# Progress signalling for the spectral product loop: products counted directly on one semaphore, with the PSUM release and the GpSimd hand-off rebased on that count

A Trainium2 kernel in raw Bass, reviewed for correctness before it was run.

## The reference

~~~python
import numpy as np
import jax
import jax.numpy as jnp
def _softmax(x, axis=-1):
    return jax.nn.softmax(x, axis=axis)
def _gelu(x):
    return jax.nn.gelu(x, approximate=True)
def _silu(x):
    return jax.nn.silu(x)
def _sigmoid(x):
    return jax.nn.sigmoid(x)
def _layernorm(x, axis=-1, eps=1e-05):
    m = jnp.mean(x, axis=axis, keepdims=True)
    v = jnp.var(x, axis=axis, keepdims=True)
    return (x - m) / jnp.sqrt(v + eps)
def _scatter_add(tgt, idx, src, axis=0):
    return tgt.at[idx].add(src)
def _segment_sum(src, seg, n):
    return jax.ops.segment_sum(src, seg, n)
kernel_name = 'mk_lm_tower_d2_tok_ids256_r4_230e69'
def setup_inputs(seed: int=0):
    np.random.seed(seed)
    _w = jnp.asarray
    def _rec_inputs():
        import jax
        import jax.numpy as jnp
        _rk = jax.random.key(seed)
        x = jax.random.randint(jax.random.fold_in(_rk, 1), (2, 1024), 0, 50257, jnp.int32)
        return x
    x = _rec_inputs()
    def _L0_tok_setup():
        import jax, jax.numpy as jnp
        import numpy as np
        VOCAB = 50257
        DIM = 64
        def _positional_table(seq_len, dim, dtype=jnp.float32):
            pos = jnp.arange(seq_len, dtype=dtype)[:, None]
            d = jnp.arange(dim)
            exponent = (d - d % 2).astype(dtype) / dim
            inv_freq = jnp.power(jnp.asarray(10000.0, dtype), -exponent)
            angle = pos * inv_freq
            return jnp.where(d % 2 == 0, jnp.sin(angle), jnp.cos(angle))
        key = jax.random.key(seed)
        k1, k2 = jax.random.split(key)
        x = jax.random.randint(k1, (32, 1024), 0, VOCAB)
        W = jax.random.normal(k2, (VOCAB, DIM), dtype=jnp.float32)
        return {'x': x, 'W': W}
    _L0_tok_all = _L0_tok_setup()
    _L0_tok_in = {k: v for k, v in _L0_tok_all.items() if k in ('W',)}
    del _L0_tok_all
    def _L0_attn_setup():
        import jax, jax.numpy as jnp
        import numpy as np
        NUM_HEADS = 8
        key = jax.random.key(seed)
        ks = jax.random.split(key, 5)
        B, N, C = (8, 4096, 64)
        x = jax.random.normal(ks[0], (B, N, C), dtype=jnp.float32)
        Wq = jax.random.normal(ks[1], (C, C), dtype=jnp.float32) * 0.02
        Wkv = jax.random.normal(ks[2], (2 * C, C), dtype=jnp.float32) * 0.02
        Wproj = jax.random.normal(ks[3], (C, C), dtype=jnp.float32) * 0.02
        bproj = jnp.zeros((C,), dtype=jnp.float32)
        return {'x': x, 'Wq': Wq, 'Wkv': Wkv, 'Wproj': Wproj, 'bproj': bproj}
    _L0_attn_all = _L0_attn_setup()
    _L0_attn_in = {k: v for k, v in _L0_attn_all.items() if k in ('Wq', 'Wkv', 'Wproj', 'bproj')}
    del _L0_attn_all
    def _L0_ffn_setup():
        import jax, jax.numpy as jnp
        import numpy as np
        B, T, C = (64, 96, 64)
        NH, NKV = (4, 2)
        HD = C // NH
        NREP = NH // NKV
        NE, TOPK = (8, 2)
        HID = int(8 / 3 * C)
        EPS_RMS = 1e-06
        def _rope_tables(t_len):
            inv_freq = 1.0 / 10000.0 ** (np.arange(0, HD, 2, dtype=np.float32) / HD)
            t = np.arange(t_len, dtype=np.float32)
            freqs = np.outer(t, inv_freq)
            emb = np.concatenate([freqs, freqs], axis=-1)
            return (jnp.asarray(np.cos(emb)), jnp.asarray(np.sin(emb)))
        def _rotate_half(x):
            h = x.shape[-1] // 2
            return jnp.concatenate([-x[..., h:], x[..., :h]], axis=-1)
        def _rmsnorm(v, w):
            return v * jax.lax.rsqrt(jnp.mean(v * v, axis=-1, keepdims=True) + EPS_RMS) * w
        key = jax.random.key(seed)
        ks = jax.random.split(key, 10)
        s = lambda k, shape: jax.random.normal(k, shape, jnp.float32) * 0.02
        return {'x': jax.random.normal(ks[0], (B, T, C), jnp.float32), 'ln1_w': jnp.ones((C,), jnp.float32), 'ln2_w': jnp.ones((C,), jnp.float32), 'wq': s(ks[1], (NH * HD, C)), 'wk': s(ks[2], (NKV * HD, C)), 'wv': s(ks[3], (NKV * HD, C)), 'wo': s(ks[4], (C, C)), 'router_w': s(ks[5], (NE, C)), 'w1': s(ks[6], (NE, HID, C)), 'w2': s(ks[7], (NE, C, HID)), 'w3': s(ks[8], (NE, HID, C))}
    _L0_ffn_all = _L0_ffn_setup()
    _L0_ffn_in = {k: v for k, v in _L0_ffn_all.items() if k in ('ln1_w', 'ln2_w', 'wq', 'wk', 'wv', 'wo', 'router_w', 'w1', 'w2', 'w3')}
    del _L0_ffn_all
    def _L1_attn_setup():
        import jax, jax.numpy as jnp
        import numpy as np
        B, N, E, H = (4, 1024, 64, 8)
        EXP = 3
        D1 = EXP * E // H * H
        HD = D1 // H
        RPE = int(min(E / 8, 32))
        LAYERS = 3
        EPS = 1e-08
        def _srms(x, d):
            rms = jnp.linalg.norm(x, axis=-1, keepdims=True) * d ** (-0.5)
            return x / (rms + EPS)
        def _rpe(idx, pos_w, pos_b, rpe_lw, rpe_lb, out_w, out_b):
            h = idx @ pos_w.T + pos_b
            for i in range(LAYERS):
                h = jax.nn.relu(_srms(h, RPE)) @ rpe_lw[i].T + rpe_lb[i]
            return jax.nn.relu(_srms(h, RPE)) @ out_w.T + out_b
        key = jax.random.key(seed)
        ks = jax.random.split(key, 9)
        s = lambda k, shape, fan: jax.random.normal(k, shape, jnp.float32) * fan ** (-0.5)
        return {'x': jax.random.normal(ks[0], (B, N, E), jnp.float32), 'u_w': s(ks[1], (D1, E), E), 'u_b': jnp.zeros((D1,), jnp.float32), 'v_w': s(ks[2], (D1, E), E), 'v_b': jnp.zeros((D1,), jnp.float32), 'o_w': s(ks[3], (E, D1), D1), 'o_b': jnp.zeros((E,), jnp.float32), 't_w': s(ks[4], (E, E), E), 't_b': jnp.zeros((E,), jnp.float32), 'pos_w': s(ks[5], (RPE, 1), 1), 'pos_b': jnp.zeros((RPE,), jnp.float32), 'rpe_lw': s(ks[6], (LAYERS, RPE, RPE), RPE), 'rpe_lb': jnp.zeros((LAYERS, RPE), jnp.float32), 'out_w': s(ks[7], (H * HD, RPE), RPE), 'out_b': jnp.zeros((H * HD,), jnp.float32)}
    _L1_attn_all = _L1_attn_setup()
    _L1_attn_in = {k: v for k, v in _L1_attn_all.items() if k in ('u_w', 'u_b', 'v_w', 'v_b', 'o_w', 'o_b', 't_w', 't_b', 'pos_w', 'pos_b', 'rpe_lw', 'rpe_lb', 'out_w', 'out_b')}
    del _L1_attn_all
    def _L1_ffn_setup():
        import jax, jax.numpy as jnp
        import numpy as np
        IN_CH = 64
        OUT_CH = 64
        key = jax.random.key(seed)
        kx, kw, kb = jax.random.split(key, 3)
        x = jax.random.normal(kx, (8, 1024, IN_CH), dtype=jnp.float32)
        bound = 1.0 / np.sqrt(IN_CH)
        weight = jax.random.uniform(kw, (OUT_CH, IN_CH), dtype=jnp.float32, minval=-bound, maxval=bound)
        bias = jax.random.uniform(kb, (OUT_CH,), dtype=jnp.float32, minval=-bound, maxval=bound)
        return {'x': x, 'weight': weight, 'bias': bias}
    _L1_ffn_all = _L1_ffn_setup()
    _L1_ffn_in = {k: v for k, v in _L1_ffn_all.items() if k in ('weight', 'bias')}
    del _L1_ffn_all
    return {'x': x, 'L0_tok_W': _L0_tok_in['W'], 'L0_attn_Wq': _L0_attn_in['Wq'], 'L0_attn_Wkv': _L0_attn_in['Wkv'], 'L0_attn_Wproj': _L0_attn_in['Wproj'], 'L0_attn_bproj': _L0_attn_in['bproj'], 'L0_ffn_ln1_w': _L0_ffn_in['ln1_w'], 'L0_ffn_ln2_w': _L0_ffn_in['ln2_w'], 'L0_ffn_wq': _L0_ffn_in['wq'], 'L0_ffn_wk': _L0_ffn_in['wk'], 'L0_ffn_wv': _L0_ffn_in['wv'], 'L0_ffn_wo': _L0_ffn_in['wo'], 'L0_ffn_router_w': _L0_ffn_in['router_w'], 'L0_ffn_w1': _L0_ffn_in['w1'], 'L0_ffn_w2': _L0_ffn_in['w2'], 'L0_ffn_w3': _L0_ffn_in['w3'], 'L1_attn_u_w': _L1_attn_in['u_w'], 'L1_attn_u_b': _L1_attn_in['u_b'], 'L1_attn_v_w': _L1_attn_in['v_w'], 'L1_attn_v_b': _L1_attn_in['v_b'], 'L1_attn_o_w': _L1_attn_in['o_w'], 'L1_attn_o_b': _L1_attn_in['o_b'], 'L1_attn_t_w': _L1_attn_in['t_w'], 'L1_attn_t_b': _L1_attn_in['t_b'], 'L1_attn_pos_w': _L1_attn_in['pos_w'], 'L1_attn_pos_b': _L1_attn_in['pos_b'], 'L1_attn_rpe_lw': _L1_attn_in['rpe_lw'], 'L1_attn_rpe_lb': _L1_attn_in['rpe_lb'], 'L1_attn_out_w': _L1_attn_in['out_w'], 'L1_attn_out_b': _L1_attn_in['out_b'], 'L1_ffn_weight': _L1_ffn_in['weight'], 'L1_ffn_bias': _L1_ffn_in['bias']}
def reference(x, L0_tok_W, L0_attn_Wq, L0_attn_Wkv, L0_attn_Wproj, L0_attn_bproj, L0_ffn_ln1_w, L0_ffn_ln2_w, L0_ffn_wq, L0_ffn_wk, L0_ffn_wv, L0_ffn_wo, L0_ffn_router_w, L0_ffn_w1, L0_ffn_w2, L0_ffn_w3, L1_attn_u_w, L1_attn_u_b, L1_attn_v_w, L1_attn_v_b, L1_attn_o_w, L1_attn_o_b, L1_attn_t_w, L1_attn_t_b, L1_attn_pos_w, L1_attn_pos_b, L1_attn_rpe_lw, L1_attn_rpe_lb, L1_attn_out_w, L1_attn_out_b, L1_ffn_weight, L1_ffn_bias):
    import jax
    import jax.numpy as jnp
    def _L0_tok_ref(x, W):
        import jax, jax.numpy as jnp
        import numpy as np
        VOCAB = 50257
        DIM = 64
        def _positional_table(seq_len, dim, dtype=jnp.float32):
            pos = jnp.arange(seq_len, dtype=dtype)[:, None]
            d = jnp.arange(dim)
            exponent = (d - d % 2).astype(dtype) / dim
            inv_freq = jnp.power(jnp.asarray(10000.0, dtype), -exponent)
            angle = pos * inv_freq
            return jnp.where(d % 2 == 0, jnp.sin(angle), jnp.cos(angle))
        seq_len = x.shape[1]
        pe = _positional_table(seq_len, W.shape[1], W.dtype)
        return W[x] + pe[None, :, :]
    def _L0_attn_ref(x, Wq, Wkv, Wproj, bproj):
        import jax, jax.numpy as jnp
        import numpy as np
        NUM_HEADS = 8
        B, N, C = x.shape
        h = NUM_HEADS
        d = C // h
        q = jnp.einsum('bnc,oc->bno', x, Wq).reshape(B, N, h, d).transpose(0, 2, 1, 3)
        kv = jnp.einsum('bnc,oc->bno', x, Wkv).reshape(B, N, 2, h, d)
        k = kv[:, :, 0].transpose(0, 2, 1, 3)
        v = kv[:, :, 1].transpose(0, 2, 1, 3)
        q = jax.nn.elu(q) + 1.0
        k = jax.nn.elu(k) + 1.0
        k_sum = k.sum(axis=2)
        D_inv = 1.0 / jnp.maximum(jnp.einsum('bhnd,bhd->bhn', q, k_sum), 1e-06)
        context = jnp.einsum('bhnd,bhne->bhde', k, v)
        attn = jnp.einsum('bhnd,bhde->bhne', q, context) * D_inv[..., None]
        out = attn.transpose(0, 2, 1, 3).reshape(B, N, C)
        out = jnp.einsum('bnc,oc->bno', out, Wproj) + bproj
        return out
    def _L0_ffn_ref(x, ln1_w, ln2_w, wq, wk, wv, wo, router_w, w1, w2, w3):
        import jax, jax.numpy as jnp
        import numpy as np
        B, T, C = (64, 96, 64)
        NH, NKV = (4, 2)
        HD = C // NH
        NREP = NH // NKV
        NE, TOPK = (8, 2)
        HID = int(8 / 3 * C)
        EPS_RMS = 1e-06
        def _rope_tables(t_len):
            inv_freq = 1.0 / 10000.0 ** (np.arange(0, HD, 2, dtype=np.float32) / HD)
            t = np.arange(t_len, dtype=np.float32)
            freqs = np.outer(t, inv_freq)
            emb = np.concatenate([freqs, freqs], axis=-1)
            return (jnp.asarray(np.cos(emb)), jnp.asarray(np.sin(emb)))
        def _rotate_half(x):
            h = x.shape[-1] // 2
            return jnp.concatenate([-x[..., h:], x[..., :h]], axis=-1)
        def _rmsnorm(v, w):
            return v * jax.lax.rsqrt(jnp.mean(v * v, axis=-1, keepdims=True) + EPS_RMS) * w
        Bx, Tx, Cx = x.shape
        h = _rmsnorm(x, ln1_w)
        q = (h @ wq.T).reshape(Bx, Tx, NH, HD).transpose(0, 2, 1, 3)
        k = (h @ wk.T).reshape(Bx, Tx, NKV, HD).transpose(0, 2, 1, 3)
        v = (h @ wv.T).reshape(Bx, Tx, NKV, HD).transpose(0, 2, 1, 3)
        cos, sin = _rope_tables(Tx)
        cos, sin = (cos[None, None], sin[None, None])
        q = q * cos + _rotate_half(q) * sin
        k = k * cos + _rotate_half(k) * sin
        k = jnp.repeat(k, NREP, axis=1)
        v = jnp.repeat(v, NREP, axis=1)
        scores = jnp.einsum('bhtd,bhsd->bhts', q, k) / jnp.sqrt(jnp.float32(HD))
        causal = jnp.tril(jnp.ones((Tx, Tx), dtype=bool))
        scores = jnp.where(causal[None, None], scores, jnp.float32(-1e+30))
        att = jax.nn.softmax(scores, axis=-1)
        y = jnp.einsum('bhts,bhsd->bhtd', att, v).transpose(0, 2, 1, 3).reshape(Bx, Tx, Cx)
        x = x + y @ wo.T
        flat = _rmsnorm(x, ln2_w).reshape(-1, Cx)
        probs = jax.nn.softmax(flat @ router_w.T, axis=-1)
        tp, ti = jax.lax.top_k(probs, TOPK)
        tp = tp / (jnp.sum(tp, axis=-1, keepdims=True) + 1e-09)
        weights = jnp.sum(tp[..., None] * jax.nn.one_hot(ti, NE, dtype=flat.dtype), axis=1)
        out = jnp.zeros_like(flat)
        for e in range(NE):
            hh = jax.nn.silu(flat @ w1[e].T) * (flat @ w3[e].T)
            out = out + weights[:, e:e + 1] * (hh @ w2[e].T)
        return x + out.reshape(Bx, Tx, Cx)
    def _L1_attn_ref(x, u_w, u_b, v_w, v_b, o_w, o_b, t_w, t_b, pos_w, pos_b, rpe_lw, rpe_lb, out_w, out_b):
        import jax, jax.numpy as jnp
        import numpy as np
        B, N, E, H = (4, 1024, 64, 8)
        EXP = 3
        D1 = EXP * E // H * H
        HD = D1 // H
        RPE = int(min(E / 8, 32))
        LAYERS = 3
        EPS = 1e-08
        def _srms(x, d):
            rms = jnp.linalg.norm(x, axis=-1, keepdims=True) * d ** (-0.5)
            return x / (rms + EPS)
        def _rpe(idx, pos_w, pos_b, rpe_lw, rpe_lb, out_w, out_b):
            h = idx @ pos_w.T + pos_b
            for i in range(LAYERS):
                h = jax.nn.relu(_srms(h, RPE)) @ rpe_lw[i].T + rpe_lb[i]
            return jax.nn.relu(_srms(h, RPE)) @ out_w.T + out_b
        b, n, _ = x.shape
        u = jax.nn.silu(x @ u_w.T + u_b)
        v = jax.nn.silu(x @ v_w.T + v_b)
        v = v.reshape(b, n, H, HD).transpose(0, 2, 1, 3)
        pos_idx = jnp.arange(1, n, dtype=jnp.float32)
        idx = jnp.concatenate([jnp.zeros((1,), jnp.float32), pos_idx, jnp.zeros((1,), jnp.float32), -pos_idx[::-1]])[:, None]
        a = _rpe(idx, pos_w, pos_b, rpe_lw, rpe_lb, out_w, out_b)
        a = a.reshape(2 * n, H, HD).transpose(1, 0, 2)
        yf = jnp.fft.rfft(v, 2 * n, axis=-2)
        af = jnp.fft.rfft(a, 2 * n, axis=-2)[None]
        out = jnp.fft.irfft(af * yf, 2 * n, axis=-2)[:, :, :n, :]
        out = out.transpose(0, 2, 1, 3).reshape(b, n, D1)
        out = u * out @ o_w.T + o_b
        x_r = jax.nn.silu(_srms((x - out) @ t_w.T + t_b, D1))
        return x + x_r
    def _L1_ffn_ref(x, weight, bias):
        import jax, jax.numpy as jnp
        import numpy as np
        IN_CH = 64
        OUT_CH = 64
        return jnp.einsum('bsi,oi->bso', x, weight) + bias
    h = _L0_tok_ref(x, L0_tok_W)
    h = h + _L0_attn_ref(_layernorm(h, axis=-1), L0_attn_Wq, L0_attn_Wkv, L0_attn_Wproj, L0_attn_bproj)
    h = h + _L0_ffn_ref(_layernorm(h, axis=-1), L0_ffn_ln1_w, L0_ffn_ln2_w, L0_ffn_wq, L0_ffn_wk, L0_ffn_wv, L0_ffn_wo, L0_ffn_router_w, L0_ffn_w1, L0_ffn_w2, L0_ffn_w3)
    h = h + _L1_attn_ref(_layernorm(h, axis=-1), L1_attn_u_w, L1_attn_u_b, L1_attn_v_w, L1_attn_v_b, L1_attn_o_w, L1_attn_o_b, L1_attn_t_w, L1_attn_t_b, L1_attn_pos_w, L1_attn_pos_b, L1_attn_rpe_lw, L1_attn_rpe_lb, L1_attn_out_w, L1_attn_out_b)
    h = h + _L1_ffn_ref(_layernorm(h, axis=-1), L1_ffn_weight, L1_ffn_bias)
    return h
_drawn_inputs = setup_inputs
def setup_inputs(seed=0):
    import zlib
    import numpy as np
    out = dict(_drawn_inputs(seed))
    spreads = {'L0_attn_bproj': (0.0, 0.1),
     'L0_ffn_ln1_w': (1.0, 0.6),
     'L0_ffn_ln2_w': (1.0, 0.6),
     'L1_attn_u_b': (0.0, 0.376),
     'L1_attn_v_b': (0.0, 0.1),
     'L1_attn_o_b': (0.0, 2.0),
     'L1_attn_t_b': (0.0, 2.0),
     'L1_attn_pos_b': (0.0, 2.0),
     'L1_attn_rpe_lb': (0.0, 0.589),
     'L1_attn_out_b': (0.0, 0.441)}
    factors = {'L0_attn_Wq': 8.0,
     'L0_attn_Wkv': 8.0,
     'L0_attn_Wproj': 7.379,
     'L0_ffn_wq': 8.0,
     'L0_ffn_wk': 8.0,
     'L0_ffn_wv': 8.0,
     'L0_ffn_wo': 8.0,
     'L0_ffn_router_w': 8.0,
     'L0_ffn_w1': 8.0,
     'L0_ffn_w2': 8.0,
     'L0_ffn_w3': 8.0,
     'L1_ffn_bias': 4.926}
    for name, (base, spread) in spreads.items():
        noise = np.random.default_rng([zlib.crc32(name.encode()), seed]).standard_normal(out[name].shape)
        drawn = base * np.exp(spread * noise) if base else spread * noise
        out[name] = jnp.asarray(drawn.astype(out[name].dtype))
    for name, factor in factors.items():
        out[name] = (out[name] * factor).astype(out[name].dtype)
    return out
~~~

## The kernel before

This version passed the check below.

Parts that the change does not touch are left out, as marked.

~~~python
from contextlib import ExitStack
import numpy as np
import concourse.bass as bass
from concourse import mybir
F32 = mybir.dt.float32
F32R = mybir.dt.float32r
BF16 = mybir.dt.bfloat16
I32 = mybir.dt.int32
ALU = mybir.AluOpType
ACT = mybir.ActivationFunctionType
AXX = mybir.AxisListType.X
P = 128
B, N, C = 2, 1024, 64
NT = N // P
H1 = 8
NH, NKV, HD = 4, 2, 16
NE, HID = 8, 170
NPAIR = NE // 2
REM = HID - P
D1 = 192
R = 8
LAYERS = 3
L = N // 2
NB = N // L
NW = 3
WINDOW = {(0, 0): 0, (0, 1): 1, (1, 0): 2, (1, 1): 0}
NU = L // 2 // P
NM = L // P
NK = L // P
CONSTANTS = {n: i + 1 for i, n in enumerate(("geo_zero", "geo_ones", "va1_ones", "va2_zero", "va2_ones", "wst_zero",
                                             "wpc_zero", "k_ones"))}
NORMS = {"var1": 1, "var2": 2, "msq2": 3, "var2b": 4, "var3": 5, "var3b": 6, "var4": 7,
         "std1": 1, "std2": 2, "rms2": 3, "rms2b": 4, "std3": 5, "rms3b": 6, "std4": 7}
EARLY_AF = 7
GR = R + 1
NEG = -1.0e30
TERMS_Q = [0, 0, 0, 1, 1, 2]
TERMS_K = [0, 1, 2, 0, 1, 0]
MROW = 16 * len(TERMS_Q)
KROWS = MROW + 3
TOPK_OFF = float(NE)
LAG = 4
GSLOTS = LAG + 1
ALL_PAIRS = 4 * NPAIR
DOWNS = {(n, n3): [] for n in range(ALL_PAIRS) for n3 in range(3)}
for _n in range(LAG, ALL_PAIRS):
    if _n < 2 * LAG:
        DOWNS[_n, 1] += [m for m in (2 * (_n - LAG) - 1,) if m >= 0]
        DOWNS[_n, 2] += [2 * (_n - LAG)]
    else:
        DOWNS[_n, 2] += [_n - 1]
DOWNS[ALL_PAIRS - 1, 2].append(ALL_PAIRS - 1)
ROW_CHUNKS = [(hh, i, c) for hh in range(NH) for i in range(NT) for c in range(i // 4 + 1)]
EARLY = 12
WIDE = len(ROW_CHUNKS) + EARLY
def row_bank(n):
    return n % 6 if n < WIDE else n % 2
def row_free(n):
    return n - 5 if n < WIDE + 2 else n - 1
def col_heads(j):
    return [(hh,) for hh in range(NH)] if j < 4 else [(0, 1), (2, 3)]
COL_STEPS = [(j, heads) for j in range(NT) for heads in col_heads(j)]
def col_steps(b, j):
    return b * len(COL_STEPS) + sum(len(col_heads(i)) for i in range(j + 1))
WCOLS = {}
_at = 0
for _n, _w in (("q1", P), ("kv1", 2 * P), ("proj1", P), ("q2", P), ("q2r", P), ("k2", 64), ("k2r", 64), ("v2", 64),
               ("wo2", P), ("v3", 2 * D1), ("u3", 2 * D1), ("o3", 3 * P), ("t3", P), ("w4", P),
               ("bproj", P), ("ub", 2 * D1), ("vb", 2 * D1), ("ob", P), ("tb", P), ("b4", P), ("ln2", P),
               ("ln1", 1), ("mask_c", P), ("mask_k", 16), ("eidx", P), ("enum", P)):
    WCOLS[_n] = (_at, _at + _w)
    _at += _w
WTOT = _at
RCOLS = {}
_at = 0
for _n, _w in (("lag", 2 * P), ("ones", P), ("l0", P), ("l1", P), ("l2", P), ("pw", 1), ("pb", 1), ("b0", 1), ("b1", 1),
               ("b2", 1), ("outw", NW * D1), ("alt", NM * 2)):
    RCOLS[_n] = (_at, _at + _w)
    _at += _w
RTOT = _at
ECOLS = {}
_at = 0
for _n, _w in (("w1", 12 * P), ("w3", 12 * P), ("rt", 8), ("w2m", NE * 64), ("w2r", NPAIR * P), ("ii", 64)):
    ECOLS[_n] = (_at, _at + _w)
    _at += _w
ETOT = _at
NSPLIT = ECOLS["rt"][1]
def spread(v, dim, n):
    v = v.unsqueeze(dim)
    shape = list(v.shape)
    shape[dim] = n
    return v.broadcast_to(shape)
def build(nc, idx, emb, pe, wpack, rpack, epack, ident, bfc, rope, tm, tu, tk, scr_q, scr_k, out):
    with ExitStack() as ctx:
        def sb(name, shape, dt=F32):
            return ctx.enter_context(nc.sbuf_tensor(name, shape, dt))
        def sem(name):
            return ctx.enter_context(nc.semaphore(name))
        ps = ctx.enter_context(nc.psum_tensor("ps", [P, 8, 512], F32))
# ... lines 100 to 106 left out
        tu_s = sb("tu_s", [P, 2, NU, L])
        tk_s = sb("tk_s", [P, 2, NK, L // 2])
        h = sb("h", [P, NT, B, C])
        xc = sb("xc", [P, NT, B, C])
# ... lines 111 to 152 left out
        zacc = (xc[:].rearrange("p j b c -> p (j b c)"), sq[:].rearrange("p j b c -> p (j b c)"))
        us, vs, osp, prd = plan(arena, ([NT, 384], F32), ([NT, 384], F32), ([NB * NK, 2, 384], F32), ([4, 2, 384], F32))
        _, yT3 = plan(arena, ([NT, 384], F32), ([NT, 3, P], F32))
        gt2 = sb("gt2", [P, P])
        af = sb("af", [P, NK, 2, NW, D1])
        afx = sb("afx", [P, 2, NW, D1])
        cbd = sb("cbd", [P, 144])
# ... lines 160 to 166 left out
        with ExitStack() as experts:
            e_hi, e_lo, xs = (experts.enter_context(nc.sbuf_tensor(n, sh, F32R)) for n, sh in (
# ... lines 169 to 173 left out
        kr = kr_[0:64]
        veo, y3, ssum = plan(share, ([2, NB, NU, 384], F32), ([2, 384], F32), ([2 * NB, 2, 384], F32))
        ld_idx, ld_pe, ld_rp, ld_id, ld_w, ld_bf, ld_rope, ld_m, ld_e, ld_u, ld_k = (
            sem(n) for n in ("ld_idx", "ld_pe", "ld_rp", "ld_id", "ld_w", "ld_bf", "ld_rope", "ld_m", "ld_e", "ld_u", "ld_k"))
# ... lines 178 to 220 left out
            for b in range(B):
                sp.wait_ge(S("max_pieces"), b + 1)
                for pc in range(3):
                    sp.dma_start(qst[MROW + pc:MROW + pc + 1, b * NH:(b + 1) * NH, :],
                                 mrow[:, pc, :]).then_inc(S("max_rows"), 16)
            for a in range(2):
                sp.wait_ge(S("final"), a + 1)
                sp.dma_start(out[:, a * 512:(a + 1) * 512],
                             sq[:, 4 * a:4 * a + 4].rearrange("p j b c -> p (j b c)")).then_inc(S("stored"), 16)
            sp.wait_ge(S("stored"), 32)
        @block.gpsimd
        def _(pool):
            def step(ins):
                chain[0] += 1
                ins.then_inc(pool_chain, 1)
                pool.wait_ge(pool_chain, chain[0])
            chain = [0]
            pool.wait_ge(ld_idx, 16)
            for j in range(NT):
                for b in range(B):
                    n = j * B + b
                    nc.gpsimd.indirect_dma_start(
                        xc[:, j, b, :], None, emb,
                        bass.IndirectOffsetOnAxis(ap=idx_s[:, n:n + 1], axis=0)).then_inc(gathered[j // 4], 16)
            nc.gpsimd.memset(geo[:], 0.0).then_inc(S("constants"), 1)
            pool.wait_ge(S("constants"), CONSTANTS["geo_zero"])
            nc.gpsimd.memset(geo[:, 0, :, 0:NW * GR].rearrange("p q (d n) -> p q d n", n=GR)[:, :, :, R], 2.0).then_inc(S("constants"), 1)
            nc.gpsimd.memset(va1[:, :, P:P + 1], 1.0).then_inc(S("constants"), 1)
            nc.gpsimd.memset(va2[:], 0.0).then_inc(S("constants"), 1)
            pool.wait_ge(S("constants"), CONSTANTS["va2_zero"])
            nc.gpsimd.memset(va2[:, :, :, :, HD:HD + 1], 1.0).then_inc(S("constants"), 1)
            nc.gpsimd.memset(wst[:], 0.0).then_inc(S("constants"), 1)
            pool.wait_ge(S("constants"), CONSTANTS["wst_zero"])
            nc.gpsimd.memset(wpc[:], 0.0).then_inc(S("constants"), 1)
            pool.wait_ge(S("constants"), CONSTANTS["wpc_zero"])
            nc.gpsimd.memset(kst[MROW:KROWS], 1.0).then_inc(S("constants"), 1)
            for t in range(4):
                b, hf = t // 2, t % 2
                for pr in range(NPAIR):
                    n = t * NPAIR + pr
                    pool.wait_ge(S("zpair"), n + 1)
                    z = zacc[b][:, hf * 512:(hf + 1) * 512]
                    if pr == 0:
                        nc.gpsimd.tensor_copy(z, zp_[:, n % 2, :]).then_inc(S("zsum"), 1)
                    else:
                        pool.wait_ge(S("zsum"), n)
                        nc.gpsimd.tensor_tensor(z, z, zp_[:, n % 2, :], ALU.add).then_inc(S("zsum"), 1)
            pool.wait_ge(S("uv_silu"), NT)
            nc.gpsimd.tensor_tensor(veo[:, 1, 1], vs[:, 4:6], vs[:, 6:8], ALU.subtract).then_inc(S("folded_pool"), 1)
            for n in range(NB * NK):
                kt, i = n // NB, n % NB
                for o in range(NB):
                    q = NB * n + o
                    pool.wait_ge(S("prd"), q + 1)
                    if i == 0:
                        dst = osp[:, o * NK + kt]
                    else:
                        dst = ssum[:, (kt % 2) * NB + o]
                        if kt >= 2:
                            pool.wait_ge(S("spectra"), NB * (kt - 2) + o + 1)
                    p1, p2 = prd[:, 2 * (q % 2)], prd[:, 2 * (q % 2) + 1]
                    nc.gpsimd.tensor_tensor(dst[:, 0], p1[:, 0], p1[:, 1], ALU.subtract).then_inc(S("part"), 1)
                    nc.gpsimd.tensor_tensor(dst[:, 1], p2[:, 0], p2[:, 1], ALU.add).then_inc(S("part"), 1)
        @block.tensor
        def _(pe):
            def transposes(src, banks, ready, done, values=(1, 2)):
                for j in range(NT):
                    if j % 4 == 0:
                        pe.wait_ge(ready, values[j // 4])
                    ins = nc.tensor.transpose(ps[:, banks + j // 4, (j % 4) * P:(j % 4 + 1) * P],
                                              src[:, j].rearrange("p b c -> p (b c)"), idt[:])
                    if j % 4 == 3:
                        ins.then_inc(done, 1)
            def projection(x, weights, banks, done):
                for j in range(NT):
                    if j % 4 == 0:
                        pe.wait_ge(S(x + ("_lo", "_hi")[j // 4]), 1)
                    ins = mm(ps[:, banks + j // 4, (j % 4) * P:(j % 4 + 1) * P], xT[:, j * P:(j + 1) * P], W(weights))
                    if j % 4 == 3:
                        ins.then_inc(done, 1)
            def keep_warm(n, bank):
                for _ in range(n):
                    mm(ps[:, bank], ident_b, bfc_s[:, 0:512])
            pe.wait_ge(ld_rp, 16)
            pe.wait_ge(ld_id, 16)
            for i in range(LAYERS + 1):
                pe.wait_ge(S("r_sq"), i + 1)
                mm(ps[:, 0, 0:2 * P], RP("ones"), rh[:, 1]).then_inc(S("r_ss"), 1)
                if i < LAYERS:
                    pe.wait_ge(S("r_act"), i + 1)
                    mm(ps[:, 1, 0:2 * P], RP("l%d" % i), rh[:, 3]).then_inc(S("r_lin"), 1)
                if i == LAYERS - 1:
                    pe.wait_ge(ld_bf, 16)
                    keep_warm(7, 7)
            transposes(sq, 2, S("n1"), S("T1"))
            pe.wait_ge(ld_w, 16)
            for c in range(2):
                pe.wait_ge(S(("xT1_lo", "xT1_hi")[c]), 1)
                mm(ps[:, 4 + c], W("q1"), xT[:, c * 512:(c + 1) * 512]).then_inc(S("q1"), 1)
            pe.wait_ge(S("r_act"), LAYERS + 1)
            nc.tensor.transpose(ps[:, 7, 0:P], rh[:, 3, 0:P], idt[:])
            nc.tensor.transpose(ps[:, 7, P:2 * P], rh[:, 3, P:2 * P], idt[:]).then_inc(S("r_T"), 1)
            KVB = (0, 1, 2, 3)
            for j in range(NT):
                mm(ps[:, KVB[j // 2], (j % 2) * 256:(j % 2 + 1) * 256], xT[:, j * P:(j + 1) * P], W("kv1")).then_inc(S("kv1"), 1)
            keep_warm(6, 6)
            pe.wait_ge(S("constants"), CONSTANTS["va1_ones"])
# ... lines 328 to 354 left out
            def transfer(n, bank):
                lhs = gt2[:] if n == 2 * NK else gt[:, 1 - n % 2, n // 2 * P:(n // 2 + 1) * P]
                for x in range(2):
                    ins = mm(ps[:, bank + x, 0:288], lhs, RP("outw")[:, x * 288:(x + 1) * 288])
# ... lines 359 to 375 left out
            pe.wait_ge(S("krot"), 1)
            for n in range(EARLY_AF, 2 * NK + 1):
                transfer(n, 2 * (n - EARLY_AF))
            pe.wait_ge(S("stacks0"), 12 * 16)
            pe.wait_ge(S("constants"), CONSTANTS["k_ones"])
            pe.wait_ge(S("af_done"), 2 * NK + 2)
            pe.wait_ge(ld_bf, 16)
            def score_rows(b, n):
# ... lines 384 to 515 left out
                       tile_position=(0, 64 * k), skip_group_check=True)
                mm(o, E("w2r", pr * P, (pr + 1) * P), gh[:, n % GSLOTS, 2, :], start=False, stop=True,
                   skip_group_check=True).then_inc(S("down"), 1)
            def experts_out(t):
                b, hf = t // 2, t % 2
                pe.wait_ge(S("zsum"), NPAIR * (t + 1))
                if t == 0:
                    pe.wait_ge(S("gated"), 3 * ALL_PAIRS - 1)
                for j in range(4 * hf, 4 * hf + 4):
                    ins = mm(ps[:, hf, (j % 4) * P + b * 64:(j % 4) * P + b * 64 + 64], zacc[b][:, j * P:(j + 1) * P], E("ii"))
                if b == 1:
                    ins.then_inc(S("moe"), 1)
            order = [(t, pr) for t in range(4) for pr in range(NPAIR)]
            for n, (t, pr) in enumerate(order):
                for n3 in range(3):
                    up(t, pr, n3)
                    for m in DOWNS[n, n3]:
                        down(*order[m])
                        if m == ALL_PAIRS - 2:
                            experts_out(0)
                if n == LAG - 1:
                    pe.wait_ge(S("wpc"), 3)
                    for j in range(NT):
                        ins = mm(ps[0:96, 6 + j // 4, (j % 4) * P:(j % 4 + 1) * P], wpc[:, j].rearrange("p q e -> p (q e)"), ident_b)
                    ins.then_inc(S("wT"), 1)
            for t in (2, 1, 3):
                experts_out(t)
            keep_warm(22, 6)
            transposes(x1, 2, S("n3"), S("T3"))
            def uv(n):
                tile = n % NT
                at = (tile // 4) * L + (1 - tile // 2 % 2) * (L // 2) + tile % 2 * P
                bank = 4 + n % 4 if n < NT else tile
                mm(ps[:, bank, 0:384], xT[:, at:at + P], W(("v3", "u3")[n // NT])).then_inc(S("uv"), 1)
            for n in range(2 * NT):
                if 4 <= n < NT:
                    pe.wait_ge(S("uv_read"), n - 3)
                if n % 4 == 0 and n < NT:
                    pe.wait_ge(S(("xT3_lo", "xT3_hi")[n // 4]), 2)
                if n >= NT + 4:
                    pe.wait_ge(S("uv_read"), n - 7)
                uv(n)
            pe.wait_ge(ld_u, 32)
            for n in range(NB * NK):
                kt, i = n // NB, n % NB
                if n < 4:
                    pe.wait_ge(S("uv_read"), NT + 2 * n + 2)
                if n == 0:
                    pe.wait_ge(S("folded"), 2)
                if n == 1:
                    pe.wait_ge(S("folded"), 3)
                    pe.wait_ge(S("folded_pool"), 1)
                if n >= 4:
                    pe.wait_ge(S("spec_read"), n - 3)
                for s in range(2):
                    for u in range(NU):
                        ins = mm(ps[:, 2 * (n % 4) + s, 0:384], tu_s[:, s, u, kt * P:(kt + 1) * P], veo[:, s, i, u, :],
                                 start=(u == 0), stop=(u == NU - 1))
                ins.then_inc(S("spec"), 1)
            pe.wait_ge(ld_k, 32)
            def back_transposes(unit):
                if unit == 0:
                    pe.wait_ge(S("spec_read"), NB * NK)
                for k in range(2):
                    n = 2 * unit + k
                    pe.wait_ge(S("y3"), n + 1)
                    if n >= 2:
                        pe.wait_ge(S("yT3"), n - 1)
                    for c in range(3):
                        ins = nc.tensor.transpose(ps[:, 4 + n % 2, c * P:(c + 1) * P],
                                                  y3[:, n % 2, c * P:(c + 1) * P], idt[:])
                    ins.then_inc(S("yTp"), 1)
            def output_projection(blk):
                pe.wait_ge(S("yT3"), 2 * NU * (blk + 1))
                for jj in range(4):
                    n = 2 * (2 * blk + jj - 2) if jj >= 2 else 2 * (2 * blk + 1 - jj) + 1
                    for c in range(3):
                        ins = mm(ps[:, 6 + blk, jj * P:(jj + 1) * P], yT3[:, n, c, :], W("o3", c * P, (c + 1) * P),
                                 start=(c == 0), stop=(c == 2))
                ins.then_inc(S("o3"), 1)
            for unit in range(NB * NU):
                blk, u = unit // NU, unit % NU
                if unit < 2:
                    pe.wait_ge(S("spec_read"), 5 + unit)
                else:
                    pe.wait_ge(S("inv_read"), unit - 1)
                for kt in range(NK):
                    pe.wait_ge(S("spectra"), NB * kt + blk + 1)
                    for s in range(2):
                        ins = mm(ps[:, 2 * (unit % 2) + s, 0:384], tk_s[:, s, kt, u * P:(u + 1) * P],
                                 osp[:, blk * NK + kt, s], start=(kt == 0), stop=(kt == NK - 1))
                ins.then_inc(S("inv"), 1)
                if unit >= 1:
                    back_transposes(unit - 1)
            output_projection(0)
            back_transposes(NB * NU - 1)
            output_projection(1)
            keep_warm(4, 3)
            transposes(xc, 4, S("d3"), S("T3b"))
            projection("xT3b", "t3", 0, S("t3"))
            keep_warm(46, 7)
            transposes(sq, 2, S("n4"), S("T4"))
            projection("xT4", "w4", 4, S("o4"))
        @block.scalar
        def _(act):
            chain = [0]
            def step(ins):
                chain[0] += 1
                ins.then_inc(act_chain, 1)
                act.wait_ge(act_chain, chain[0])
            def evac(bank, done_wait, value, out_sem, scale=None):
                act.wait_ge(done_wait, value)
                if scale is None:
                    nc.scalar.copy(xT[:, 0:512], ps[:, bank]).then_inc(out_sem, 1)
                else:
                    nc.scalar.activation(xT[:, 0:512], ps[:, bank], ACT.Copy, scale=scale).then_inc(out_sem, 1)
            def squares(i, src):
                for a in range(2):
                    act.wait_ge(S("centred"), 2 * i + a + 1)
                    nc.scalar.activation(sq[:, 4 * a:4 * a + 4], src[:, 4 * a:4 * a + 4], ACT.Square).then_inc(S("squared"), 1)
            loads = [0]
            def next_function(func):
                nc.scalar.activation(unused[:, loads[0]:loads[0] + 1], idt[0:1, 0:1], func)
                loads[0] += 1
            act.wait_ge(ld_id, 16)
            next_function(ACT.Sqrt)
            act.wait_ge(ld_rp, 16)
            nc.scalar.activation(rh[:, 0], RP("lag"), ACT.Identity, scale=RP("pw"), bias=RP("pb")).then_inc(S("r_h"), 1)
            for i in range(LAYERS):
                act.wait_ge(S("r_ss"), i + 1)
                if i >= 1:
                    act.wait_ge(S("r_act"), i)
                nc.scalar.activation(rh[:, 2], ps[:, 0, 0:2 * P], ACT.Sqrt, scale=1.0 / R).then_inc(S("r_rms"), 1)
                act.wait_ge(S("r_lin"), i + 1)
                nc.scalar.activation(rh[:, 0], ps[:, 1, 0:2 * P], ACT.Identity, bias=RP("b%d" % i)).then_inc(S("r_h"), 1)
            squares(0, xc)
            act.wait_ge(S("mean_squares"), NORMS["var1"])
# ... lines 653 to 674 left out
            def af_copy(n, bank):
                act.wait_ge(S("afp"), n + 1)
                dst = afx[:, 1] if n == 2 * NK else af[:, n // 2, n % 2]
                nc.scalar.copy(dst.rearrange("p d c -> p (d c)").rearrange("p (x c) -> p x c", x=2),
                               ps[:, bank:bank + 2, 0:288]).then_inc(S("af_done"), 1)
# ... lines 680 to 701 left out
            nc.scalar.copy(va2[:, :, :, :, 0:HD],
                           ps[:, 4].rearrange("p (j b k d) -> p j b k d", j=NT, b=B, k=NKV)).then_inc(S("va2"), 1)
            for n in range(EARLY_AF, 2 * NK + 1):
                af_copy(n, 2 * (n - EARLY_AF))
            act.wait_ge(S("af_done"), 1)
            nc.scalar.copy(afx[:, 0], af[:, 0, 0]).then_inc(S("af_done"), 1)
            for b in range(B):
                for step_n, (j, heads) in enumerate(COL_STEPS):
# ... lines 710 to 768 left out
            next_function(ACT.Sqrt)
            for unit in range(NB * NU):
                act.wait_ge(S("inv"), unit + 1)
                if unit >= 1:
                    act.wait_ge(S("inv_read"), unit)
                nc.scalar.copy(tmp[:, 0:384], ps[:, 2 * (unit % 2), 0:384]).then_inc(S("inv_even"), 1)
                for k in range(2):
                    if unit >= 1:
                        y_columns(2 * (unit - 1) + k)
            for n in range(2 * NB * NU - 2, 2 * NB * NU):
                y_columns(n)
            evac(4, S("T3b"), 1, S("xT3b_lo"))
# ... lines 781 to 794 left out
        def _(dve):
            V = nc.vector
# ... lines 797 to 807 left out
            def per_token(v):
                return spread(v, 2, C)
            def flat3(t):
                return t[:].rearrange("p j b c -> p (j b) c")
# ... lines 812 to 825 left out
            def centre(i, var_sem, complete=None):
                for a in range(2):
                    if complete:
                        complete(a)
                    step(V.tensor_reduce(hst(0, a), half3(h, a), AXX, ALU.add))
                    V.scalar_tensor_tensor(out=half3(xc, a), in0=spread(hst(0, a), 2, C), scalar=-1.0 / C, in1=half3(h, a),
                                           op0=ALU.mult, op1=ALU.add).then_inc(S("centred"), 1)
                square_sums(i)
                V.tensor_scalar(st[:, 2], st[:, 1], 1.0 / C, 1e-5, ALU.mult, ALU.add).then_inc(var_sem, 1)
            def scale_rows(dst, src, k, done):
                for a in range(2):
                    V.tensor_tensor(half3(dst, a), half3(src, a), spread(hst(k, a), 2, C), ALU.mult).then_inc(done, 1)
            def add_bank(t, banks, ready):
                def complete(a):
# ... lines 840 to 865 left out
            def embed(a):
# ... lines 867 to 869 left out
                js = slice(4 * a, 4 * a + 4)
                step(V.tensor_tensor(h[:, js], xc[:, js], spread(pe_s[:, js], 2, B), ALU.add))
            centre(0, S("mean_squares"), embed)
            square(LAYERS)
# ... lines 874 to 910 left out
            for a in range(2):
# ... lines 912 to 915 left out
                V.tensor_tensor(sq[:, js].rearrange("p j b (g d) -> p j (b g) d", d=8),
                                nd[:, js, 0:P].rearrange("p j (g d) -> p j g d", d=8),
                                spread(den[:, js], 3, 8), ALU.mult).then_inc(S("attn1"), 1)
            step(V.tensor_tensor(h[:].rearrange("p j b c -> p j (b c)"), h[:].rearrange("p j b c -> p j (b c)"),
                                 spread(W("bproj"), 1, NT), ALU.add))
            evac(5, S("T1b"), 2, S("xT1b_hi"))
            centre(1, S("mean_squares"), add_bank(h, 0, S("o1")))
# ... lines 923 to 945 left out
            dve.wait_ge(S("qrot"), 3)
            for n, (x, pcs, t) in enumerate(((qr[:], pieces_q, tmp[:]), (kr[:], pieces_k[0:64], qf1[0:64]))):
                dve.wait_ge(S("rounded"), n + 1)
                V.tensor_tensor(t, x, pcs[:, 0], ALU.subtract).then_inc(S("rest"), 1)
            for n, (pcs, t) in enumerate(((pieces_q, tmp[:]), (pieces_k[0:64], qf1[0:64]))):
                dve.wait_ge(S("rounded"), n + 3)
                V.tensor_tensor(pcs[:, 2], t, pcs[:, 1], ALU.subtract).then_inc(S("k_pieces"), 1)
            dve.wait_ge(S("k_pieces"), 2)
            dve.wait_ge(ld_e, 32)
            dve.wait_ge(S("af_done"), 2 * NK + 2)
            V.tensor_copy(e_hi[:], e_raw).then_inc(S("e_split"), 1)
            dve.wait_ge(S("e_split"), 1)
# ... lines 958 to 983 left out
            def divide(b, js):
# ... lines 985 to 988 left out
                V.tensor_tensor(sq[:, js, b, :].rearrange("p j (h d) -> p j h d", d=HD), y[:, :, :, 0:HD],
                                spread(dn, 3, HD), ALU.mult).then_inc(S("yn"), 1)
            dve.wait_ge(S("pv"), NT)
            V.tensor_copy(yT[:, 0, 512:N], ps[:, 7]).then_inc(S("yT_hi"), 1)
# ... lines 993 to 1008 left out
            for a in range(2):
                step(V.tensor_tensor(half3(xc, a), half3(x1, a), spread(hst(4, a), 2, C), ALU.mult))
                step(V.tensor_tensor(halfj(xc, a), halfj(xc, a), spread(W("ln2"), 1, 4), ALU.mult))
                hi, lo = (fhl[:, 4 * a:4 * a + 4, :, q, :].rearrange("p j b c -> p (j b) c") for q in range(2))
                V.tensor_copy(hi.bitcast(F32R), half3(xc, a)).then_inc(S("fhl"), 1)
# ... lines 1014 to 1019 left out
            g3 = lambda k: rw[:, k].rearrange("p (g e) -> p g e", e=NE)
            each = lambda v: spread(v, 2, NE)
            dve.wait_ge(S("logits"), 1)
            lg = ps[:, 6, 0:P].rearrange("p (g e) -> p g e", e=NE)
# ... lines 1024 to 1060 left out
            gate()
            dve.wait_ge(S("constants"), CONSTANTS["wpc_zero"])
            pieces_w = [wpc[:, :, q, 0:B * NE] for q in range(3)]
            w16, r16 = (rw[:, k].rearrange("p (j e) -> p j e", e=B * NE) for k in (7, 0))
            V.tensor_copy(pieces_w[0], w16).then_inc(S("wpc"), 1)
            dve.wait_ge(S("wpc"), 1)
            step(V.tensor_tensor(r16, w16, pieces_w[0], ALU.subtract))
            gate()
            V.tensor_copy(pieces_w[1], r16).then_inc(S("wpc"), 1)
            dve.wait_ge(S("wpc"), 2)
            V.tensor_tensor(pieces_w[2], r16, pieces_w[1], ALU.subtract).then_inc(S("wpc"), 1)
            for n in range(ALL_PAIRS):
                for n3 in range(3):
                    if gates[0] <= 3 * n + n3:
                        gate()
                    for d in DOWNS[n, n3]:
                        weigh(d)
            centre(3, S("mean_squares"), add_bank(h, 0, S("moe")))
            dve.wait_ge(S("roots"), NORMS["std3"])
            step(V.reciprocal(st[:, 4], st[:, 3]))
            scale_rows(x1, xc, 4, S("n3"))
            dve.wait_ge(S("T3"), 2)
            V.tensor_copy(xT[:, L:L + L // 2], ps[:, 3, 0:L // 2][:, ::-1]).then_inc(S("xT3_hi"), 1)
            V.tensor_copy(xT[:, L + L // 2:N], ps[:, 3, L // 2:L]).then_inc(S("xT3_hi"), 1)
            def uv_bias(n):
                dve.wait_ge(S("uv"), n + 1)
                bank = 4 + n % 4 if n < NT else n % NT
                dst = (vs if n < NT else us)[:, n % NT]
                V.tensor_tensor(dst, ps[:, bank, 0:384], W("vb" if n < NT else "ub"), ALU.add).then_inc(S("uv_read"), 1)
            for n in range(NT + 4):
                uv_bias(n)
            dve.wait_ge(S("uv_silu"), NT)
            V.tensor_tensor(veo[:, 0, 0], vs[:, 0:2], vs[:, 2:4], ALU.add).then_inc(S("folded"), 1)
            V.tensor_tensor(veo[:, 1, 0], vs[:, 0:2], vs[:, 2:4], ALU.subtract).then_inc(S("folded"), 1)
            V.tensor_tensor(veo[:, 0, 1], vs[:, 4:6], vs[:, 6:8], ALU.add).then_inc(S("folded"), 1)
            for n in range(NT + 4, 2 * NT):
                uv_bias(n)
            def spectra(kt, o):
                q = NB * (NB * kt + 1) + o
                dve.wait_ge(S("part"), 2 * (q + 1))
                V.tensor_tensor(osp[:, o * NK + kt], osp[:, o * NK + kt], ssum[:, (kt % 2) * NB + o],
                                ALU.add).then_inc(S("spectra"), 1)
            dve.wait_ge(S("af_done"), 2 * NK + 2)
            for n in range(NB * NK):
                kt, i = n // NB, n % NB
                dve.wait_ge(S("spec"), n + 1)
                pcs = ps[:, 2 * (n % 4):2 * (n % 4) + 2, 0:384].rearrange("p s (b c) -> p s b c", b=B)
                for o in range(NB):
                    q, d = NB * n + o, WINDOW[i, o]
                    if q >= 2:
                        dve.wait_ge(S("part"), 2 * (q - 1))
                    own, cross = (prd[:, 2 * (q % 2) + x].rearrange("p s (b c) -> p s b c", b=B) for x in range(2))
                    sc = (afx[:] if kt == 0 else af[:, kt])[:, :, d]
                    step(V.tensor_tensor(own, pcs, spread(af[:, kt, ::-1, d], 2, B), ALU.mult))
                    ins = V.tensor_tensor(cross, pcs, spread(sc, 2, B), ALU.mult)
                    ins.then_inc(S("prd"), 1)
                dve.wait_ge(S("prd"), NB * (n + 1))
                V.tensor_copy(st[:, 9, 0:1], st[:, 4, 0:1]).then_inc(S("spec_read"), 1)
                if i == 0 and kt >= 1:
                    for o in range(NB):
                        spectra(kt - 1, o)
            for o in range(NB):
                spectra(NK - 1, o)
            step(V.tensor_tensor(flat2(h), flat2(h), flat2(x1), ALU.add))
            step(V.tensor_tensor(xc[:].rearrange("p j b c -> p j (b c)"), x1[:].rearrange("p j b c -> p j (b c)"),
                                 spread(W("ob"), 1, NT), ALU.subtract))
            dve.wait_ge(S("uv_silu"), 2 * NT)
            for unit in range(NB * NU):
                dve.wait_ge(S("inv_even"), unit + 1)
                odd = ps[:, 1 + 2 * (unit % 2), 0:384]
                if unit >= 1:
                    dve.wait_ge(S("yTp"), 2 * unit)
                step(V.tensor_tensor(y3[:, 0], tmp[:, 0:384], odd, ALU.add))
                V.tensor_tensor(y3[:, 1], tmp[:, 0:384], odd, ALU.subtract).then_inc(S("inv_read"), 1)
                dve.wait_ge(S("inv_read"), unit + 1)
                at = 4 * (unit // NU) + unit % NU
                V.tensor_tensor(y3[:, 0], y3[:, 0], us[:, at], ALU.mult).then_inc(S("y3"), 1)
                V.tensor_tensor(y3[:, 1], y3[:, 1], us[:, at + NU], ALU.mult).then_inc(S("y3"), 1)
            for a in range(2):
                dve.wait_ge(S("o3"), a + 1)
                V.tensor_tensor(half2(xc, a), half2(xc, a), ps[:, 6 + a], ALU.subtract).then_inc(S("d3"), 1)
            evac(5, S("T3b"), 2, S("xT3b_hi"))
            for a in range(2):
                dve.wait_ge(S("t3"), a + 1)
                V.tensor_tensor(halfj(xc, a), ps[:, a].rearrange("p (j x) -> p j x", j=4), spread(W("tb"), 1, 4),
                                ALU.add).then_inc(S("centred"), 1)
            square_sums(4)
            V.tensor_copy(st[:, 2], st[:, 1]).then_inc(S("mean_squares"), 1)
            dve.wait_ge(S("roots"), NORMS["rms3b"])
            step(V.tensor_scalar(st[:, 3], st[:, 3], 1e-8, None, ALU.add))
            step(V.reciprocal(st[:, 4], st[:, 3]))
            scale_rows(xc, xc, 4, S("e3"))
            def add_branch(a):
                dve.wait_ge(S("xr"), a + 1)
                step(V.tensor_tensor(half2(h, a), half2(h, a), half2(xc, a), ALU.add))
            centre(5, S("mean_squares"), add_branch)
            dve.wait_ge(S("roots"), NORMS["std4"])
            step(V.reciprocal(st[:, 4], st[:, 3]))
            scale_rows(sq, xc, 4, S("n4"))
            evac(3, S("T4"), 2, S("xT4_hi"))
            hj = h[:].rearrange("p j b c -> p j (b c)")
            step(V.tensor_tensor(hj, hj, spread(W("b4"), 1, NT), ALU.add))
            for a in range(2):
                dve.wait_ge(S("o4"), a + 1)
                V.tensor_tensor(half2(sq, a), half2(h, a), ps[:, 4 + a], ALU.add).then_inc(S("final"), 1)
def positions():
    pos = np.arange(N, dtype=np.float32)[:, None]
    d = np.arange(C)
    inv = np.power(np.float32(10000.0), -((d - d % 2).astype(np.float32) / np.float32(C))).astype(np.float32)
    ang = (pos * inv).astype(np.float32).astype(np.float64)
    pe = np.where(d % 2 == 0, np.sin(ang), np.cos(ang)).astype(np.float32)
    return np.ascontiguousarray(pe.reshape(NT, P, C).transpose(1, 0, 2))
def rope_tables():
# ... lines 1174 to 1177 left out
    t = np.stack([np.tile(np.cos(emb).T, (P // HD, 1)), np.tile((np.sin(emb) * sign).T, (P // HD, 1))], 1)
    return np.ascontiguousarray(t.astype(np.float32))
def fourier_tables():
# ... lines 1181 to 1192 left out
    lay = lambda t, n: np.ascontiguousarray(t.reshape(2, n, P, -1).transpose(0, 2, 1, 3).astype(np.float32))
    return (lay(tm, NM), lay(tu, NU), lay(tk, NK),
            alt.reshape(NM, P, 2).transpose(1, 0, 2).reshape(P, -1).astype(np.float32))
def kernel(**inputs):
# ... lines 1197 to 1213 left out
    rows = lambda v, n=1: np.broadcast_to(np.tile(v, n)[None], (P, v.size * n))
# ... lines 1215 to 1236 left out
    put("ln1", np.tile(a["L0_ffn_ln1_w"], 2)[:, None])
# ... lines 1238 to 1240 left out
    put("eidx", np.broadcast_to(np.tile(np.arange(NE) + NE, 16).astype(f32)[None], (P, P)))
    put("enum", np.broadcast_to(np.tile(np.arange(NE), 16).astype(f32)[None], (P, P)))
# ... lines 1243 to 1254 left out
    for i in range(LAYERS):
# ... lines 1256 to 1259 left out
        rput("b%d" % i, np.tile(a["L1_attn_rpe_lb"][i], groups)[:, None])
    rput("pw", np.tile(a["L1_attn_pos_w"][:, 0], groups)[:, None])
    rput("pb", np.tile(a["L1_attn_pos_b"], groups)[:, None])
# ... lines 1263 to 1304 left out
    args = {n: nc.dram_tensor(n, v.shape, mybir.dt.from_np(v.dtype), kind="ExternalInput").ap() for n, v in arrays.items()}
    args["scr_q"] = nc.dram_tensor("scr_q", (3, P, N), BF16, kind="Internal").ap()
    args["scr_k"] = nc.dram_tensor("scr_k", (3, 64, N), BF16, kind="Internal").ap()
    args["out"] = nc.dram_tensor("out", (P, NT * B * C), F32, kind="ExternalOutput").ap()
# ... lines 1309 to 1313 left out
~~~

## The change

In the frequency-domain product loop, each VectorE multiply, `own` and `cross`, now announces its own completion on `prd`. This lets VectorE issue products back to back, without waiting for its own results. The marker copy that raised `spec_read` is removed. TensorE learns that a spectrum's banks are free from the product count, `PRODUCTS = 2 * NB` per spectrum, and GpSimd waits for two counts per product pair.

~~~diff
--- before.py
+++ after.py
@@ -31,8 +31,9 @@
                                              "wpc_zero", "k_ones"))}
 NORMS = {"var1": 1, "var2": 2, "msq2": 3, "var2b": 4, "var3": 5, "var3b": 6, "var4": 7,
          "std1": 1, "std2": 2, "rms2": 3, "rms2b": 4, "std3": 5, "rms3b": 6, "std4": 7}
 EARLY_AF = 7
+PRODUCTS = 2 * NB
 GR = R + 1
 NEG = -1.0e30
 TERMS_Q = [0, 0, 0, 1, 1, 2]
 TERMS_K = [0, 1, 2, 0, 1, 0]
@@ -270,9 +271,9 @@
             for n in range(NB * NK):
                 kt, i = n // NB, n % NB
                 for o in range(NB):
                     q = NB * n + o
-                    pool.wait_ge(S("prd"), q + 1)
+                    pool.wait_ge(S("prd"), 2 * (q + 1))
                     if i == 0:
                         dst = osp[:, o * NK + kt]
                     else:
                         dst = ssum[:, (kt % 2) * NB + o]
@@ -565,18 +566,18 @@
                 if n == 1:
                     pe.wait_ge(S("folded"), 3)
                     pe.wait_ge(S("folded_pool"), 1)
                 if n >= 4:
-                    pe.wait_ge(S("spec_read"), n - 3)
+                    pe.wait_ge(S("prd"), PRODUCTS * (n - 3))
                 for s in range(2):
                     for u in range(NU):
                         ins = mm(ps[:, 2 * (n % 4) + s, 0:384], tu_s[:, s, u, kt * P:(kt + 1) * P], veo[:, s, i, u, :],
                                  start=(u == 0), stop=(u == NU - 1))
                 ins.then_inc(S("spec"), 1)
             pe.wait_ge(ld_k, 32)
             def back_transposes(unit):
                 if unit == 0:
-                    pe.wait_ge(S("spec_read"), NB * NK)
+                    pe.wait_ge(S("prd"), PRODUCTS * (NB * NK))
                 for k in range(2):
                     n = 2 * unit + k
                     pe.wait_ge(S("y3"), n + 1)
                     if n >= 2:
@@ -595,9 +596,9 @@
                 ins.then_inc(S("o3"), 1)
             for unit in range(NB * NU):
                 blk, u = unit // NU, unit % NU
                 if unit < 2:
-                    pe.wait_ge(S("spec_read"), 5 + unit)
+                    pe.wait_ge(S("prd"), PRODUCTS * (5 + unit))
                 else:
                     pe.wait_ge(S("inv_read"), unit - 1)
                 for kt in range(NK):
                     pe.wait_ge(S("spectra"), NB * kt + blk + 1)
@@ -1110,13 +1111,10 @@
                     if q >= 2:
                         dve.wait_ge(S("part"), 2 * (q - 1))
                     own, cross = (prd[:, 2 * (q % 2) + x].rearrange("p s (b c) -> p s b c", b=B) for x in range(2))
                     sc = (afx[:] if kt == 0 else af[:, kt])[:, :, d]
-                    step(V.tensor_tensor(own, pcs, spread(af[:, kt, ::-1, d], 2, B), ALU.mult))
-                    ins = V.tensor_tensor(cross, pcs, spread(sc, 2, B), ALU.mult)
-                    ins.then_inc(S("prd"), 1)
-                dve.wait_ge(S("prd"), NB * (n + 1))
-                V.tensor_copy(st[:, 9, 0:1], st[:, 4, 0:1]).then_inc(S("spec_read"), 1)
+                    V.tensor_tensor(own, pcs, spread(af[:, kt, ::-1, d], 2, B), ALU.mult).then_inc(S("prd"), 1)
+                    V.tensor_tensor(cross, pcs, spread(sc, 2, B), ALU.mult).then_inc(S("prd"), 1)
                 if i == 0 and kt >= 1:
                     for o in range(NB):
                         spectra(kt - 1, o)
             for o in range(NB):
~~~

## The check

The check is the build for the chip, then a run in the instruction-level simulator with its race detector on. The run must end, and the outputs must be finite and agree with the reference within bounds. The ways it can end:

A. it passes
B. a data race: two accesses to the same memory (SBUF, PSUM or DRAM) that nothing orders, a PSUM bank conflict among them
C. a semaphore race: a wait that different increments can meet, or an increment or clear that is not ordered with a wait and can change what the wait sees
D. deadlock or hang: instructions wait on each other for ever, whether the build finds the cycle, the simulator stops, or the run times out
E. NaN or inf turns up in an output or on the way
F. wrong values: finite, but they differ from the reference by more than the check allows
G. a read of memory that was never written or still holds another tile's data, or an access out of bounds
H. the build refuses the kernel: no space, an operand or instruction that the hardware rules do not allow, or a check of the builder such as low-precision accumulation
I. the chip stops the program with an error

## The review, before the run

Sizes: `NB = 2` and `NK = 4`, so the loop has 8 trips of `n` and 16 values of `q`. It makes 32 increments of `prd`. `PRODUCTS = 4` is the number of increments per trip.

**`prd` hand-off, VectorE to GpSimd.** `own` and `cross` of pair `q` are increments 2q+1 and 2q+2. GpSimd waits for `2 * (q + 1)`, so both are included. Before, `step` proved `own` complete; now its own increment does.
- For q = 0 and 1 there is no `part` wait, so four increments can be in flight together. A wait for 2 could go wrong only if VectorE completions left program order.
- The earlier version, which passed, already relies on that order. The three `folded` operations are issued in a row while TensorE waits for 2 and then 3. `scale_rows` issues two increments against waits for 1 and 2.
- Every visible `prd` increment is VectorE's, so no second producer can meet the wait.

**Reuse of `prd` slots.** Pair q writes slots `2 * (q % 2) + x`, last used by q-2. `dve.wait_ge(S("part"), 2 * (q - 1))` requires both GpSimd operations of every pair up to q-2. Each of those followed the wait on its products, so write-after-read and write-after-write are both ordered. `own` and `cross` write different slots and only share reads, so dropping the wait between them loses no dependency.

**PSUM release.** Trip n ≥ 4 overwrites the two banks of trip n-4 after `prd >= PRODUCTS * (n - 3)`.
- n = 4 waits for 4 (q = 0, 1) and n = 7 waits for 16 (trips 0 to 3). That includes both reads for each `o`.
- Inverse unit 0 uses banks 0 and 1, last read by trip 4. It waits for 20, which is trips 0 to 4.
- Inverse unit 1 uses banks 2 and 3, last read by trip 5. It waits for 24.
- `back_transposes(0)` waits for 32, the final total. That clears banks 4 and 5 and, through TensorE's order, banks 6 and 7 for `output_projection`.

No threshold exceeds the total.

**Deadlock.** The tightest circle is VectorE on `part`, GpSimd on `prd` and `spectra`, and TensorE on `prd`.
- After trip 2, `spectra(0, o)` waits for `part` 6 and 8. Those are pairs 2 and 3, whose products are already issued.
- GpSimd's first `ssum` reuse is at q = 10 and needs `spectra` 1, issued after trip 2. At q = 14 it needs `spectra` 3, issued after trip 4.
- TensorE at n = 7 needs q ≤ 7, and q = 7 needs GpSimd only up to q = 5.

Each wait points to earlier work.

**Dependencies the removed `step` could have covered by accident.** After the loop VectorE reads `x1`, written by `scale_rows` without a step. `dve.wait_ge(S("T3"), 2)` comes after transposes that waited for both `n3` increments, so that read stays ordered. `us` is read after `uv_silu` reaches `2 * NT`. `osp` and `ssum` are read after the `part` wait. `yT3` overlays `vs`, but TensorE has waited for `folded` and `folded_pool` well before any back transpose.

**Removed marker copy.** It wrote `st[:, 9, 0:1]` only to carry an increment. No shown line reads that slot. `st[:, 4]` is otherwise unchanged.

**Shapes, hardware rules and numerics.** Operands, access patterns and arithmetic order are unchanged. Each product has one PSUM tensor input and one SBUF input, which the Trainium skill's PSUM page allows. The Vector engine page's hang needs two SBUF tensor inputs starting in different quadrants, and these products have only one. `PRODUCTS` is defined after `NB`.

**Least trust.** The parts left out, chiefly ScalarE before the inverse units and the load queue, could hold another wait on `spec_read`, which nothing raises any more, or on the old `prd` scale. ScalarE's visible copies there depend on `inv` and `inv_read`, and the tables have their own load semaphores. Nothing in that role needs the removed signal.

Chances: A 0.93, B 0.02, C 0.015, D 0.02, E 0.002, F 0.005, G 0.003, H 0.004, I 0.001.

Forecast: A

## The result

The version passed the check.

## Which parts matter

Each of these was run through the same check:

- the change without its part at lines 274 to 274 (from `pool.wait_ge(S("prd"), q + 1)`) of the kernel before: failed with a data race ("RaceCondition: Single-core race (core 0) / READ(arena) without proper synchronization with prior op WRITE(arena) which is DVE instruction #344, but this READ is only synchronized with DVE instructions through #343. / Prior Instruction I-3109 : DVE TensorTensor out=[dt.float32@arena_set+13056:[[16384, 128], [1, 768]]] in=[dt.float32@ps_set:[[4096, 128], [512, 2], [1, 384]], dt.float32@afx_set:[[1152, 128], [576, 2], [0, 2], [1, 192]]] op=AluOpType.mult  update:S[prd]++1")
- the change without its part at lines 569 to 569 (from `pe.wait_ge(S("spec_read"), n - 3)`) of the kernel before: deadlocked ("DeadlockException: Deadlock detected! / simulate(): machine quiescent with 45 timeline(s) still parked — deadlock: /   core 0 I-111: parked on SemWait { wait: SyncWait { sync_type: semaphore, id: 124, ant_name: Some("final"), wait_mode: sem_ge_imm, wait_value: Some(1), wait_reg: None }, receive_overhead_ns: 0 }")
- the change without its part at lines 1114 to 1118 (from `step(V.tensor_tensor(own, pcs, spread(af[:, kt, ::-1, d], 2, B), ALU.m`) of the kernel before: deadlocked ("DeadlockException: Deadlock detected! / simulate(): machine quiescent with 56 timeline(s) still parked — deadlock: /   core 0 I-111: parked on SemWait { wait: SyncWait { sync_type: semaphore, id: 124, ant_name: Some("final"), wait_mode: sem_ge_imm, wait_value: Some(1), wait_reg: None }, receive_overhead_ns: 0 }")

## Why

With `NB = 2` and `NK = 4` the loop makes 8 trips, 16 pairs `q` and 32 increments of `prd`. Both producers are on VectorE, so every wait is a threshold in one engine's sequence.

**GpSimd reading the products.** Pair q's `own` is increment 2q+1 and its `cross` is 2q+2. `pool.wait_ge(S("prd"), 2 * (q + 1))` covers both. With the old `q + 1` left in place, the run ended in a data race on a VectorE multiply that reads `afx`, the operand of `cross` when `kt == 0`. The report says the read is synchronized only through #343, while the write is #344. At q = 0 the old wait of 1 covers `own` only, and `cross` is the next VectorE instruction, which fits the report.

**Reuse of the product slots.** `dve.wait_ge(S("part"), 2 * (q - 1))` holds pair q until GpSimd has finished pair q-2, the last user of its slots. `own` and `cross` write different slots and neither reads the other's output, so the wait that `step` made between them ordered no dependency between the two; the completion of `own` that it proved for GpSimd is now counted by its own increment.

**PSUM release on TensorE.** Trip n ≥ 4 overwrites the banks of trip n-4. The new wait, `PRODUCTS * (n - 3)`, is 4 at n = 4 and 16 at n = 7, exactly the increments of trips 0 to n-4. Inverse units 0 and 1 wait for 20 and 24, and the first back transposes wait for 32, the total. A smaller `PRODUCTS` would let TensorE overwrite banks still being read, by count (not run).

**The removed semaphore.** The old line `pe.wait_ge(S("spec_read"), n - 3)` was kept in one run. In code order TensorE stops there at n = 4, waiting for 1. The VectorE marker copy that used to raise `spec_read` is gone, so no shown line can release it. VectorE then waits in trip 4 for `spec` to reach 5, and GpSimd waits at q = 8 for `prd` to reach 18 while the count stays at 16. The printed wait on `final` is the output store, a downstream victim.

**Old VectorE body with new waits.** Here each pair raises `prd` once. GpSimd passes q = 0 when pairs 0 and 1 have completed. At q = 1 it waits for `prd` 4, which needs pair 3. VectorE issues pair 2, then stops before pair 3 at `part` 4, which needs GpSimd to finish pair 1. Each waits for the other. This is counted from the code; the message prints only the wait on `final`. So the producer and consumer edits hold only together.

**The longer circle.** After trip 2, `spectra(0, o)` waits for `part` 6 and 8, pairs 2 and 3, already issued. GpSimd first reuses `ssum` at q = 10 and needs `spectra` 1, raised after trip 2. Each wait points to earlier work.

**What the evidence does not settle.** The edits to the inverse units and to `back_transposes` were not left out separately. Keeping either old wait should stop TensorE, since no shown line raises `spec_read` (not run). Nor is any speed gain shown.

## On a chip

The counts identify products only if VectorE completes them in issue order. The Trainium skill's tensor engine page calls VectorE's queue strict FIFO, and its PSUM page says updates attached to an engine instruction fire on completion, which supports this, though neither sentence states the order of completions outright. No run on a chip is shown, so the back-to-back products and the bank release are untested there.

## The review in hindsight

The forecast was right. The deciding step was to write the pair as increments "2q+1 and 2q+2" and hold every consumer against them: 2 per pair for GpSimd, 4 per trip for TensorE, with 20, 24 and 32 at the hand-over to the inverse units. The runs with parts left out show that the old GpSimd threshold is too low and that a wait kept on the removed signal deadlocks.

It also asked what the removed `step` might have ordered by accident, and closed that with the disjoint slots of `own` and `cross` and the waits behind `x1`, `us` and `osp`. Naming another wait on `spec_read` as the place of least trust pointed at the right kind of slip: a stale wait of that sort does deadlock the kernel. No real flaw stands out.

## What to carry to other kernels

When a semaphore changes from one count per group to one per instruction, recompute every threshold on it in all engines together. The runs show a stale threshold racing, and a new threshold with the old producer deadlocking. When a signal is removed, search for every wait on it: here a single one left behind stopped the kernel, and the report may name only a wait far downstream. Before dropping a wait between two instructions of one engine, check that neither reads or overwrites what the other writes, and that no later instruction or wait, on any engine, relied on it as proof that the first had completed.
